# A change to a kernel

A Trainium2 kernel in raw Bass. Each change is traced through the code before it is run; then its result is given, and at the end why.

## The inputs

From the reference program:

~~~python
kernel_name = 'mk_conv_preact_d4_conv_nhwc32_r2_df3bb2'
~~~

The reference program's inputs, by name, type and shape:

~~~text
x: float32 [32, 32, 32, 32]
L0_conv_weight: float32 [1, 32, 32, 32, 32, 9]
L0_conv_bias_p: float32 [1, 32, 32, 32]
L0_conv_gamma: float32 [32]
L0_conv_beta: float32 [32]
L1_conv_weights: float32 [32, 32, 32, 32, 3, 3]
L2_conv_weight: float32 [1, 32, 32, 32, 32, 9]
L2_conv_bias_p: float32 [1, 32, 32, 32]
L2_conv_gamma: float32 [32]
L2_conv_beta: float32 [32]
L3_conv_weight: float32 [32, 32, 560, 32]
L3_conv_idx_a: int32 [496]
L3_conv_idx_b: int32 [496]
~~~

## The kernel

This version passes the check below. Parts that the changes do not touch are left out, as marked.

~~~python
from contextlib import ExitStack
import concourse.bass as bass
from concourse import mybir
F32 = mybir.dt.float32
F16 = mybir.dt.float16
BF16 = mybir.dt.bfloat16
I32 = mybir.dt.int32
ALU = mybir.AluOpType
ACT = mybir.ActivationFunctionType
X = mybir.AxisListType.X
P = 128
B = C = H = W = 32
G = 4
V = 32 // G
TAPS = 3
STATE = V * W * B
BLOCK = W * B
BLOCKS = 8
PIECES = 4
COLS = W // PIECES
CHUNKS = BLOCKS * PIECES
KINDS = 3
REACH = TAPS * C
CHUNK = KINDS * COLS * REACH
PIECE = COLS * B
ABS_DVE = 2048
SLOTS = 8
FIRST_SLOT = (0, 0, 4)
FRONT = 8
PE_SUMS = (((0, 3), (3, 6)), ((0, 4), (4, 8)))
DVE_SQUARES = 5
XSLOTS = 4
GN_COUNT = C * H * 2
BN_COUNT = B * H * W
GN_EPS = 1e-5
BN_EPS = 1e-5
HALF_SCALE = 1024.0
MASKS = 2
PAIRS = W * (W - 1) // 2
FEATS = 2 * W + PAIRS
PT = 4
TILED = PT * P
SQUARES = TILED - PAIRS
C4 = 4
NK = V * C // C4
POS = G * C4
FCOL = POS * B
PART = C * B
KPART = C // C4
GROUP = 4
NGROUP = NK // GROUP
WSLOTS = 4
WSTEP = PT * POS * W
HALF = GROUP // 2
GT = GROUP * PT
GCOLS = GROUP * C4 * B
OWN = G // 2 * C4 * W
STEP = WSTEP + OWN
HCOLS = HALF * C4 * B
ASLOTS = 2
BSLOTS = 4
FSLOTS = 8
LSLOTS = 3
TILES = NK * PT
PILED = 6
PHALF = PART // 2
def build(nc, x, w_conv, bias, gamma_beta, w_pairs, mats, sel_rows, sel_index, split, out):
    ctx = ExitStack()
    with ctx:
        def sb(name, shape, dt):
            return ctx.enter_context(nc.sbuf_tensor(name, shape, dt))
        def sem(name):
            return ctx.enter_context(nc.semaphore(name))
        def sems(name, n):
            return [sem(f"{name}{i}") for i in range(n)]
        state_a = sb("state_a", [P, STATE + BLOCK], F32)
        state_b = sb("state_b", [P, STATE + BLOCK], F32)
        wring = sb("wring", [P, SLOTS, CHUNK], F32)[:, :, :]
        signs = sb("signs", [P, PIECES, CHUNK], F16)[:, :, :]
        near = sb("near", [P, PIECES, PIECE], F32)[:, :, :]
        beyond = sb("beyond", [P, PIECES, PIECE], F32)[:, :, :]
        nothing = sb("nothing", [P, PIECE], F32)[:, :]
        xn_ring = sb("xn_ring", [P, XSLOTS, PIECE], F32)
        bias_sb = [sb(f"bias{m}", [P, BLOCKS * W], F32) for m in range(2)]
        gb_sb = sb("gb_sb", [P, 4], F32)
        mats_sb = sb("mats_sb", [P, 5, P], F32)
        same_half, everywhere, same_channel, same_pair, identity = (mats_sb[:, n, :] for n in range(5))
        stats = sb("stats", [P, 6, 512], F32)
        red = stats[:, 0:2, :]
        mean, rstd, tmp_a, tmp_b = (stats[:, n, :] for n in range(2, 6))
        MB = BLOCKS * B
        sums = stats[:, 0:2, :].rearrange("p s n -> p (s n)")
        sums_sq = state_a[:, STATE:STATE + BLOCK]
        abs_sums = sb("abs_sums", [P, 2 * CHUNKS], F32)
        row_sums = sb("row_sums", [P, BLOCKS * W], F32)
        square_sums = sb("square_sums", [P, 2 * BLOCKS], F32)
        abs_sum = sb("abs_sum", [P, 1], F32)
        sc = sb("sc", [P, 32], F32)
        relu_sums = sb("relu_sums", [P, BLOCKS], F32)
        sel = sb("sel", [P, TILED], F16)
        row_id = sb("row_id", [P, 1], F32)
        unused = sb("unused", [P, CHUNK - ABS_DVE], BF16)
        as_f32 = signs.rearrange("p s n -> p (s n)").bitcast(F32)
        rest = as_f32[:, CHUNK:CHUNK + PIECES * PIECE].rearrange("p (j n) -> p j n", j=PIECES)
        sq_row = as_f32[:, 3 * CHUNK // 2:3 * CHUNK // 2 + BLOCK].rearrange("p (h n) -> p h n", h=2)
        sq_out = stats[:, 0, :]
        sel_i = as_f32[:, 0:TILED].bitcast(I32)
        flat = wring.rearrange("p s n -> p (s n)")
        first = SLOTS // 2 * CHUNK
        wsteps = flat[:, first:first + WSLOTS * STEP].rearrange("p (s n) -> p s n", s=WSLOTS)
        own_x = flat[:, 0:2 * GCOLS].rearrange("p (u n) -> p u n", u=2)
        first = 2 * GCOLS
        parts = flat[:, first:first + 4 * PART].bitcast(F16).rearrange("p (s g n) -> p s g n", s=2, g=G)
        flat16 = signs.rearrange("p s n -> p (s n)")
        hi_lo = flat16[:, 0:4 * PART].rearrange("p (s k n) -> p s k n", s=2, k=2)
        ring = flat16[:, 4 * PART:4 * PART + GROUP * FCOL].rearrange("p (s n) -> p s n", s=GROUP)
        feats = state_b[:, 0:FSLOTS * FCOL].rearrange("p (s n) -> p s n", s=FSLOTS)
        left = state_b[:, FSLOTS * FCOL:(FSLOTS + LSLOTS) * FCOL].rearrange("p (s n) -> p s n", s=LSLOTS)
        BESIDE = (FSLOTS + LSLOTS) * FCOL
        xn = state_b[:, BESIDE:BESIDE + 2 * PART].rearrange("p (s n) -> p s n", s=2)
        psum = ctx.enter_context(nc.psum_tensor("psum", [P, 8, 512], F32))
        x_in = sems("x_in", BLOCKS)
        consts_in = sem("consts_in")
        mats_in = sem("mats_in")
        nothing_set = sem("nothing_set")
        sel_made = sem("sel_made")
        w_in = sems("w_in", SLOTS)
        signs_made = sem("signs_made")
        sums_cleared = sem("sums_cleared")
        abs_made = sem("abs_made")
        conv_done = sem("conv_done")
        piece_begun = sem("piece_begun")
        bank_free = sems("bank_free", 2)
        near_made = sem("near_made")
        beyond_in = sems("beyond_in", PIECES)
        rest_made = sem("rest_made")
        centred = sem("centred")
        xn_made = sem("xn_made")
        hi_made = sem("hi_made")
        front_made = sem("front_made")
        norm_made = sems("norm_made", 3)
        squares = sems("squares", 4)
        gn_red = sems("gn_red", 4)
        piled = sem("piled")
        gn_red_pool = sems("gn_red_pool", 2)
        halved = sem("halved")
        gn_acc = sems("gn_acc", 4)
        gn_sums = sems("gn_sums", 4)
        gn_ready = sems("gn_ready", 4)
        row_squared = sem("row_squared")
        row_summed = sem("row_summed")
        state_done = sems("state_done", 3)
        abs_red = sems("abs_red", 2)
        abs_total = sems("abs_total", 2)
        rows_summed = sem("rows_summed")
        rows_squared = sem("rows_squared")
        bn_sums_in = sems("bn_sums_in", 2)
        bn_sums = sems("bn_sums", 2)
        bn_affine = sems("bn_affine", 2)
        relu_made = sems("relu_made", 2)
        masks_made = sems("masks_made", 2)
        masked = sems("masked", 2)
        relu_red = sems("relu_red", 2)
        relu_total = sems("relu_total", 2)
        inverse = sem("inverse")
        root = sem("root")
# ... lines 167 to 177 left out
        half_in = sem("half_in")
        split_out = sems("split_out", V)
        parts_in = sems("parts_in", V)
        ring_made = sem("ring_made")
        pairs_in = sems("pairs_in", WSLOTS)
        step_begun = sem("step_begun")
        own_copied = sem("own_copied")
# ... lines 185 to 193 left out
        def blk(t, m):
            return t[:, m * BLOCK:(m + 1) * BLOCK]
        def rows_of(t, e):
            return t[:, e * 512:(e + 1) * 512]
        def normed(layer, m, j):
            aux = states[layer][1]
            first = (m + 1) * BLOCK + j * PIECE
            return aux[:, first:first + PIECE]
        def at(e):
            return (e % 2, e // 2) if e < FRONT else divmod(e, PIECES)
        def order(m, j):
            return 2 * j + m if m < 2 else PIECES * m + j
        def needed(n):
            m, j = divmod(n, PIECES)
            return order(min(m + 1, BLOCKS - 1), j)
        def slot(layer, n):
            return (n + FIRST_SLOT[layer]) % (PIECES if layer == 1 else SLOTS)
        def loads(layer, n):
            if layer == 0:
                return n // SLOTS + 1
            if layer == 1:
                return CHUNKS // SLOTS + n // PIECES + 1
            early = CHUNKS // SLOTS + (CHUNKS // PIECES if slot(2, n) < PIECES else 0)
            return early + n // SLOTS + 1
        def wait_normed(eng, layer, e):
            if layer == 1 and e < FRONT:
                eng.wait_ge(front_made, FRONT + e + 1)
            else:
                eng.wait_ge(norm_made[layer], e + 1 - (FRONT if layer == 1 else 0))
# ... lines 223 to 235 left out
        def halves(layer, e):
            m, j = at(e)
            return normed(layer, m, j).bitcast(F16).rearrange("p (k n) -> p k n", k=2)
        @block.sync
        def _(sp):
            def load_weights(layer, n):
                s = slot(layer, n)
                sp.dma_start(wring[:, s, :], w_conv[layer][n]).then_inc(w_in[s], 16)
            def load_pairs(k):
                sp.dma_start(wsteps[:, k % WSLOTS, :], w_pairs[k]).then_inc(pairs_in[k % WSLOTS], 16)
            def signed(n):
                sp.wait_ge(signs_made, n + 1)
                sp.wait_ge(abs_made, n + 1)
            for m in range(BLOCKS):
                sp.dma_start(blk(state_a, m), blk(x, m)).then_inc(x_in[m], 16)
                if m == 1:
                    sp.dma_start(mats_sb[:, :, :], mats).then_inc(mats_in, 16)
# ... lines 253 to 256 left out
            for n in range(CHUNKS):
                if n < PIECES:
                    signed(CHUNKS - SLOTS + n)
                else:
                    sp.wait_ge(conv_done, CHUNKS + n - PIECES + 1)
                load_weights(1, n)
                if n >= CHUNKS // 2 and n % PIECES == 0:
# ... lines 264 to 266 left out
            for n in range(PIECES, CHUNKS):
                if n < SLOTS:
                    sp.wait_ge(conv_done, 2 * CHUNKS - SLOTS + n + 1)
                else:
                    signed(CHUNKS + n - SLOTS)
# ... lines 272 to 276 left out
            def put_split(i):
                sp.wait_ge(hi_split, i + 1)
                sp.wait_ge(lo_split, i + 1)
                sp.dma_start(split[i].rearrange("k p n -> p k n"), hi_lo[:, i % 2, :, :]).then_inc(split_out[i], 16)
            def get_parts(i):
                sp.wait_ge(split_out[i], 16)
                if i >= 2:
                    sp.wait_ge(ring_made, (i - 1) * KPART)
                for side in range(2):
                    for k in range(2):
                        first = (2 * side + k) * W
                        sp.dma_start(parts[first:first + W, i % 2, :, :],
                                     split[i, k].rearrange("(g w) n -> w g n", g=G)).then_inc(parts_in[i], 16)
# ... lines 290 to 304 left out
            for k in range(NK):
# ... lines 306 to 313 left out
                if k % HALF == 1 and k > HALF:
                    done = k // HALF
                    sp.wait_ge(result_made, 2 + done)
                    cols = slice((done - 1) * HALF * C4 * B, done * HALF * C4 * B)
                    sp.dma_start(out[:, cols], state_a[:, cols]).then_inc(out_sem, 16)
            sp.wait_ge(result_made, 2 + 2 * NGROUP)
            cols = slice((2 * NGROUP - 1) * HALF * C4 * B, 2 * NGROUP * HALF * C4 * B)
            sp.dma_start(out[:, cols], state_a[:, cols]).then_inc(out_sem, 16)
            sp.wait_ge(out_sem, 16 * 2 * NGROUP)
        @block.gpsimd
        def _(pool):
# ... lines 325 to 329 left out
            def xn_of(layer, e, made):
                if layer != 1:
                    pool.wait_ge(norm_made[layer], e - XSLOTS + 1)
                sub, mul = normalise(pool, layer, e)
                sub().then_inc(centred, 1)
                centre[0] += 1
                pool.wait_ge(centred, centre[0])
                mul().then_inc(made, 1)
            def low_half(layer, e):
                pool.wait_ge(hi_made, CHUNKS * (layer // 2) + e + 1)
                hv = halves(layer, e)
                pool.tensor_tensor(hv[:, 1, :], xn_ring[:, e % XSLOTS, :], hv[:, 0, :], ALU.subtract).then_inc(norm_made[layer], 1)
            def copy_near(layer, n):
                m, j = divmod(n, PIECES)
                wait_normed(pool, layer, order(m, j))
                if n >= PIECES:
                    pool.wait_ge(conv_done, CHUNKS * layer + n - PIECES + 1)
                dst, src = near[:, j, :], normed(layer, m, j)
                if layer != 1:
                    dst, src = dst.bitcast(F16), src.bitcast(F16)
                pool.tensor_copy(dst, src).then_inc(near_made, 1)
            halvings = [0]
            def sum_squares(layer, m):
                pool.wait_ge(squares[layer], m + 1)
                sq = blk(states[layer][1], m)
                width = BLOCK // 2
                while width > B:
                    pool.tensor_tensor(sq[:, 0:width], sq[:, 0:width], sq[:, width:2 * width], ALU.add).then_inc(halved, 1)
                    halvings[0] += 1
                    pool.wait_ge(halved, halvings[0])
                    width //= 2
                pool.tensor_tensor(red[:, 1, m * B:(m + 1) * B], sq[:, 0:B], sq[:, B:2 * B], ALU.add).then_inc(gn_red_pool[layer], 1)
            for layer in range(3):
                if layer < 2:
# ... lines 364 to 378 left out
            def copy_ring(k):
                if k % (2 * GROUP) == 0 and k < NK:
                    pool.wait_ge(parts_in[k // GROUP // 2] if k else half_in, 16 * 2 * 2)
                if k == GROUP:
                    pool.wait_ge(parts_in[0], 16 * 2 * 2)
                if k >= GROUP:
                    pool.wait_ge(gathered, (k - GROUP + 1) * PT)
                pool.tensor_copy(ring[:, k % GROUP, :].rearrange("p (g n) -> p g n", g=G),
                                 parts[:, k // KPART % 2, :, k % KPART * C4 * B:(k % KPART + 1) * C4 * B]).then_inc(ring_made, 1)
# ... lines 388 to 400 left out
            for i in range(1, PILED):
                pool.wait_ge(squares[3], i + 1)
                if i > 1:
                    pool.wait_ge(piled, i - 1)
                pool.tensor_tensor(blk(state_b, 0), blk(state_b, 0), blk(state_b, i), ALU.add).then_inc(piled, 1)
            m_op, r_op = (t[:, 0:B].unsqueeze(1).to_broadcast([P, C, B]) for t in (mean, rstd))
            def normalise_part(i):
                if i >= 2:
                    pool.wait_ge(squared, 4 * G * (i - 1))
                    pool.wait_ge(hi_split, i - 1)
                    pool.wait_ge(lo_split, i - 1)
                    pool.wait_ge(own_copied, 4 * G * (i - 1))
                dst, src = (t.rearrange("p (c b) -> p c b", b=B) for t in (xn[:, i % 2, :], state_a[:, i * PART:(i + 1) * PART]))
                pool.tensor_tensor(dst, src, m_op, ALU.subtract).then_inc(part_centred, 1)
                pool.wait_ge(part_centred, i)
                pool.tensor_tensor(dst, dst, r_op, ALU.mult).then_inc(part_made, 1)
# ... lines 417 to 419 left out
            for grp in range(NGROUP):
# ... lines 421 to 425 left out
                copy_own(grp, 1)
                if grp % 2 and grp // 2 + 2 < V:
                    normalise_part(grp // 2 + 2)
            copy_ring(NK)
        CONSTS = 16 * 5
        @block.scalar
        def _(act):
            def take_root(out, inv, nth):
                act.wait_ge(inverse, nth)
                act.activation(out, inv, ACT.Sqrt).then_inc(root, 1)
            def square(layer):
                st, aux = states[layer]
                for m in range(BLOCKS):
                    if layer == 0:
                        act.wait_ge(x_in[m], 16)
                    else:
                        act.wait_ge(state_done[0], m + 1)
                    act.activation(blk(aux, m), blk(st, m), ACT.Square).then_inc(squares[layer], 1)
            def sign_of(layer, n):
                done = CHUNKS * (layer // 2) + n
                act.wait_ge(w_in[slot(layer, n)], 16 * loads(layer, n))
                if done:
                    act.wait_ge(signs_made, done)
                act.activation(unused[:, :], wring[:, slot(layer, n), ABS_DVE:], ACT.Abs, accum_out=abs_sums[:, CHUNKS + n:CHUNKS + n + 1])
                act.activation(signs[:, n % PIECES, :], wring[:, slot(layer, n), :], ACT.Sign).then_inc(signs_made, 1)
            def high_half(layer, e):
                if e < FRONT:
                    act.wait_ge(front_made, FRONT * layer + e + 1)
                else:
                    act.wait_ge(xn_made, (CHUNKS - FRONT) * (layer // 2) + e - FRONT + 1)
                act.activation(halves(layer, e)[:, 0, :], xn_ring[:, e % XSLOTS, :], ACT.Copy).then_inc(hi_made, 1)
            def load_beyond(layer, n):
                m, j = divmod(n, PIECES)
                wait_normed(act, layer, needed(n))
                for quad, other in ((0, m + 1), (G - 1, m - 1)):
                    q = slice(quad * C, (quad + 1) * C)
                    src = normed(layer, other, j)[q, :] if 0 <= other < BLOCKS else nothing[q, :]
                    act.dma_start(beyond[q, j, :], src).then_inc(beyond_in[j], 16)
            def used(layer, n):
                if n >= PIECES:
                    act.wait_ge(conv_done, CHUNKS * layer + n - PIECES + 1)
            def square_half(layer, e):
                m = layer // 2
                if e or m:
                    act.wait_ge(rows_squared, 2 * BLOCKS * m + e)
                act.wait_ge(bank_free[e % 2], 1 + BLOCKS * layer + e // 2 + 1)
                act.activation(sq_out, rows_of(states[layer][1], e), ACT.Square,
                               accum_out=square_sums[:, e:e + 1]).then_inc(rows_squared, 1)
            def square_row(e):
                act.wait_ge(bank_free[e % 2], 1 + BLOCKS + e // 2 + 1)
                if e >= 2:
                    act.wait_ge(row_summed, e - 1)
                act.activation(sq_row[:, e % 2, :], rows_of(state_b, e), ACT.Square).then_inc(row_squared, 1)
            act.wait_ge(nothing_set, 1)
            for layer in range(3):
                scratch = states[layer][1]
                if layer < 2:
                    square(layer)
                if layer == 0:
                    act.wait_ge(sums_cleared, 1)
                    act.wait_ge(sel_made, 1)
                if layer == 2:
                    act.wait_ge(conv_done, CHUNKS * 2)
                    act.wait_ge(row_summed, 2 * BLOCKS)
                if layer != 1:
                    for n in range(2):
                        sign_of(layer, n)
                width = MB if layer < 2 else 512
                take_root(rstd[:, 0:width], tmp_a[:, 0:width], (1, 3, 4)[layer])
                if layer == 1:
                    for n in range(CHUNKS):
                        m, j = divmod(n, PIECES)
                        used(1, n)
                        load_beyond(1, n)
                        act.activation(rest[:, j, :].rearrange("p (q h b) -> p q h b", q=2, b=B),
                                       state_a[:, 0:STATE].rearrange("p (q h b) -> p q h b", q=BLOCKS, b=B)
                                       [:, 2 * j:2 * j + 2, PIECES * m:PIECES * (m + 1), :], ACT.Copy).then_inc(rest_made, 1)
                        if n > PIECES and j in (1, 2):
                            square_row(2 * (m - 1) + j - 1)
                    for e in range(2 * BLOCKS - 2, 2 * BLOCKS):
                        square_row(e)
                    continue
                m2 = layer // 2
                ready = 0
                for n in range(CHUNKS):
                    upto = min(CHUNKS, needed(n) + 3)
                    for e in range(ready, upto):
                        high_half(layer, e)
                    ready = max(ready, upto)
                    used(layer, n)
                    load_beyond(layer, n)
                    if n >= 2:
                        sign_of(layer, n)
                    if n > PIECES and n % PIECES in (1, 2):
                        square_half(layer, 2 * (n // PIECES - 1) + n % PIECES - 1)
                for e in range(2 * BLOCKS - 2, 2 * BLOCKS):
                    square_half(layer, e)
                take_root(sc[:, 11:12], sc[:, 15:16], (2, 0, 5)[layer])
                for m in range(BLOCKS):
                    act.wait_ge(bn_affine[m2], m + 1)
                    act.activation(blk(scratch, m), blk(scratch, m), ACT.Relu,
                                   accum_out=relu_sums[:, m:m + 1]).then_inc(relu_made[m2], 1)
                for m in range(MASKS, BLOCKS):
                    act.wait_ge(relu_made[m2], m + 1)
                    act.activation(blk(scratch, m), blk(scratch, m), ACT.Sign).then_inc(masks_made[m2], 1)
            for i in range(V):
                act.wait_ge(transposed, i + 1)
                act.activation(blk(state_b, i), blk(state_a, i), ACT.Square).then_inc(squares[3], 1)
            take_root(rstd[:, 0:B], tmp_a[:, 0:B], 6)
            def high(i):
                act.wait_ge(part_made, i + 1)
                if i >= 2:
                    act.wait_ge(split_out[i - 2], 16)
                act.activation(hi_lo[:, i % 2, 0, :], xn[:, i % 2, :], ACT.Copy, scale=HALF_SCALE).then_inc(hi_split, 1)
            def square_own(grp, half, g):
                act.wait_ge(part_made, grp // 2 + 1)
                if grp:
                    act.wait_ge(own_used, GROUP * (grp - 1) + HALF * (half + 1))
                first = grp % 2 * GCOLS + half * HCOLS
                q = g % 2 * 2 * W + W
                act.activation(own_x[q:q + W, g // 2, half * HCOLS:(half + 1) * HCOLS],
                               xn[g * W:(g + 1) * W, grp // 2 % 2, first:first + HCOLS], ACT.Square).then_inc(squared, 1)
            act.wait_ge(half_made, 1)
            act.activation(hi_lo[:, 0, 0, 0:PHALF], xn[:, 0, 0:PHALF], ACT.Copy, scale=HALF_SCALE).then_inc(hi_half, 1)
            act.wait_ge(part_made, 1)
            act.activation(hi_lo[:, 0, 0, PHALF:PART], xn[:, 0, PHALF:PART], ACT.Copy, scale=HALF_SCALE).then_inc(hi_split, 1)
            for g in range(G):
                square_own(0, 0, g)
# ... lines 554 to 568 left out
        def _(dve):
            chain = [0]
            def link(ins):
                chain[0] += 1
                ins.then_inc(dve_chain, 1)
                dve.wait_ge(dve_chain, chain[0])
            def inverse_root(out, var, tmp, eps, nth):
                link(dve.tensor_scalar(var, var, eps, None, ALU.add))
                dve.reciprocal(tmp, var).then_inc(inverse, 1)
                dve.wait_ge(root, nth)
                link(dve.tensor_tensor(tmp, out, out, ALU.mult))
                link(dve.tensor_tensor(tmp, tmp, var, ALU.mult))
                link(dve.tensor_scalar(tmp, tmp, -0.5, 1.5, ALU.mult, ALU.add))
                link(dve.tensor_tensor(out, out, tmp, ALU.mult))
            dve.memset(sc[:, :], 0.0).then_inc(bank_free[0], 1)
            dve.memset(abs_sums[:, :], 0.0).then_inc(sums_cleared, 1)
            dve.memset(row_sums[:, 0:1], 0.0).then_inc(bank_free[1], 1)
            dve.memset(row_sums[:, 1:2], 0.0).then_inc(result_made, 2)
            dve.wait_ge(consts_in, CONSTS)
            dve.tensor_scalar(sel[:, :], sel_i, row_id[:, 0:1], None, ALU.is_equal).then_inc(sel_made, 1)
            def sum_rows(side, src, m, layer):
                dve.tensor_reduce(red[:, side, m * B:(m + 1) * B], blk(src, m).rearrange("p (h b) -> p b h", b=B), X,
                                  ALU.add).then_inc(gn_red[layer], 1)
            for layer in range(3):
                st, scratch = states[layer]
                if layer < 2:
                    for m in range(DVE_SQUARES):
                        dve.wait_ge(squares[layer], m + 1)
                        sum_rows(1, scratch, m, layer)
                    for m in range(PE_SUMS[layer][-1][1], BLOCKS):
                        dve.wait_ge(x_in[m], 16)
                        sum_rows(0, st, m, layer)
                dve.wait_ge(gn_sums[layer], 1)
                width = MB if layer < 2 else 512
                total, total_sq = psum[:, 4, 0:width], psum[:, 5, 0:width]
                mn, rs, ta, tb = (t[:, 0:width] for t in (mean, rstd, tmp_a, tmp_b))
                link(dve.tensor_scalar(mn, total, 1.0 / GN_COUNT, None, ALU.mult))
                link(dve.tensor_tensor(ta, mn, mn, ALU.mult))
                link(dve.scalar_tensor_tensor(tb, total_sq, 1.0 / GN_COUNT, ta, ALU.mult, ALU.subtract))
                inverse_root(rs, tb, ta, GN_EPS, (1, 3, 4)[layer])
                dve.tensor_scalar(rs, rs, 1.0 if layer == 1 else HALF_SCALE, None, ALU.mult).then_inc(gn_ready[layer], 1)
                dve.wait_ge(gn_ready[layer], 1)
                for e in range(FRONT):
                    if layer != 1 and e >= XSLOTS:
                        dve.wait_ge(norm_made[layer], e - XSLOTS + 1)
                    sub, mul = normalise(dve, layer, e)
                    link(sub())
                    mul().then_inc(front_made, 1)
                if layer == 1:
                    link(dve.memset(sums, 0.0))
                    link(dve.memset(sums_sq, 0.0))
                    for e in range(2 * BLOCKS):
                        m, h = divmod(e, 2)
                        cols = slice(h * 512, (h + 1) * 512)
                        dve.wait_ge(conv_done, CHUNKS + PIECES * m + 3 + h)
                        dve.transpose(rows_of(scratch, e).rearrange("p (w b) -> p w b", b=B),
                                      psum[:, h, :].rearrange("p (w o) -> p w o", o=C)).then_inc(bank_free[h], 1)
                        dve.wait_ge(bank_free[h], 1 + BLOCKS + m + 1)
                        link(dve.tensor_tensor(sums[:, cols], sums[:, cols], rows_of(scratch, e), ALU.add))
                        dve.wait_ge(row_squared, e + 1)
                        dve.tensor_tensor(sums_sq[:, cols], sums_sq[:, cols], sq_row[:, h, :], ALU.add).then_inc(row_summed, 1)
                        dve.wait_ge(row_summed, e + 1)
                    continue
                m2 = layer // 2
                bias_sq = tmp_b[:, 256:512]
                link(dve.tensor_tensor(bias_sq, bias_sb[m2][:, :], bias_sb[m2][:, :], ALU.mult))
                link(dve.tensor_reduce(sc[:, 16:17], bias_sb[m2][:, :], X, ALU.add))
                link(dve.tensor_reduce(sc[:, 17:18], bias_sq, X, ALU.add))
                def evacuate(e):
                    m, h = divmod(e, 2)
                    raw = rows_of(scratch, e).rearrange("p (w b) -> p w b", b=B)
                    dve.wait_ge(conv_done, CHUNKS * layer + PIECES * m + 3 + h)
                    dve.transpose(raw, psum[:, h, :].rearrange("p (w o) -> p w o", o=C)).then_inc(bank_free[h], 1)
                    dve.wait_ge(bank_free[h], 1 + BLOCKS * layer + m + 1)
                    dve.tensor_reduce(row_sums[:, e * 16:(e + 1) * 16], raw, X, ALU.add).then_inc(rows_summed, 1)
                for n in range(CHUNKS):
                    dve.wait_ge(w_in[slot(layer, n)], 16 * loads(layer, n))
                    if n == 0 and m2:
                        dve.wait_ge(abs_red[0], 1)
                    dve.tensor_reduce(abs_sums[:, n:n + 1], wring[:, slot(layer, n), 0:ABS_DVE],
                                      X, ALU.add, apply_absolute_value=True).then_inc(abs_made, 1)
                    if n % PIECES == 3:
                        evacuate(2 * (n // PIECES))
                    if n % PIECES == 0 and n:
                        evacuate(2 * (n // PIECES) - 1)
                evacuate(2 * BLOCKS - 1)
                dve.wait_ge(abs_made, CHUNKS * (m2 + 1))
                dve.wait_ge(signs_made, CHUNKS * (m2 + 1))
                dve.tensor_reduce(abs_sum[:, :], abs_sums[:, :], X, ALU.add).then_inc(abs_red[m2], 1)
                dve.wait_ge(rows_summed, 2 * BLOCKS * (m2 + 1))
                link(dve.tensor_tensor(bias_sq, row_sums[:, :], bias_sb[m2][:, :], ALU.mult))
                link(dve.tensor_reduce(sc[:, 18:19], bias_sq, X, ALU.add))
                link(dve.tensor_reduce(sc[:, 19:20], row_sums[:, :], X, ALU.add))
                dve.wait_ge(rows_squared, 2 * BLOCKS * (m2 + 1))
                link(dve.tensor_reduce(sc[:, 20:21], square_sums[:, :], X, ALU.add))
                link(dve.tensor_scalar(sc[:, 21:22], sc[:, 18:19], 2.0, None, ALU.mult))
                link(dve.tensor_scalar(sc[:, 22:24], sc[:, 16:18], float(B), None, ALU.mult))
                dve.wait_ge(abs_total[m2], 1)
                link(dve.tensor_scalar(sc[:, 0:1], psum[:, 4, 0:1], 1.0 / (P * CHUNKS * CHUNK) / HALF_SCALE, None, ALU.mult))
                link(dve.scalar_tensor_tensor(sc[:, 2:3], sc[:, 19:20], sc[:, 0:1], sc[:, 22:23], ALU.mult, ALU.add))
                link(dve.scalar_tensor_tensor(sc[:, 24:25], sc[:, 20:21], sc[:, 0:1], sc[:, 21:22], ALU.mult, ALU.add))
                dve.scalar_tensor_tensor(sc[:, 3:4], sc[:, 24:25], sc[:, 0:1], sc[:, 23:24], ALU.mult,
                                         ALU.add).then_inc(bn_sums_in[m2], 1)
                dve.wait_ge(bn_sums[m2], 1)
                link(dve.tensor_scalar(sc[:, 6:8], psum[:, 4, 8:10], 1.0 / BN_COUNT, None, ALU.mult))
                link(dve.tensor_tensor(sc[:, 8:9], sc[:, 6:7], sc[:, 6:7], ALU.mult))
                link(dve.tensor_tensor(sc[:, 10:11], sc[:, 7:8], sc[:, 8:9], ALU.subtract))
                inverse_root(sc[:, 11:12], sc[:, 10:11], sc[:, 15:16], BN_EPS, 2 + 3 * m2)
                link(dve.tensor_tensor(sc[:, 4:5], sc[:, 11:12], gb_sb[:, 2 * m2:2 * m2 + 1], ALU.mult))
                link(dve.tensor_tensor(sc[:, 12:13], sc[:, 4:5], sc[:, 6:7], ALU.mult))
                link(dve.tensor_tensor(sc[:, 5:6], gb_sb[:, 2 * m2 + 1:2 * m2 + 2], sc[:, 12:13], ALU.subtract))
                link(dve.tensor_tensor(sc[:, 25:26], sc[:, 4:5], sc[:, 0:1], ALU.mult))
                offset = tmp_b[:, 0:BLOCKS * W]
                link(dve.tensor_scalar(offset, bias_sb[m2][:, :], sc[:, 4:5], sc[:, 5:6], ALU.mult, ALU.add))
                for m in range(BLOCKS):
                    y = blk(scratch, m).rearrange("p (r b) -> p r b", b=B)
                    off = offset[:, m * W:(m + 1) * W].unsqueeze(2).to_broadcast([P, W, B])
                    dve.scalar_tensor_tensor(y, y, sc[:, 25:26], off, ALU.mult, ALU.add).then_inc(bn_affine[m2], 1)
                for m in range(MASKS):
                    dve.wait_ge(relu_made[m2], m + 1)
                    dve.tensor_scalar(blk(scratch, m), blk(scratch, m), 0.0, None, ALU.is_gt).then_inc(masked[m2], 1)
                dve.wait_ge(relu_made[m2], BLOCKS)
                dve.tensor_reduce(sc[:, 13:14], relu_sums[:, :], X, ALU.add).then_inc(relu_red[m2], 1)
                dve.wait_ge(relu_total[m2], 1)
                link(dve.tensor_scalar(sc[:, 14:15], psum[:, 4, 24:25], 1.0 / (BN_COUNT * C), None, ALU.mult))
                for m in range(BLOCKS):
# ... lines 695 to 698 left out
                    dve.scalar_tensor_tensor(blk(st, m), blk(scratch, m), sc[:, 14:15], blk(st, m),
                                             ALU.mult, ALU.add).then_inc(state_done[layer], 1)
                    if layer == 2:
                        dve.wait_ge(state_done[2], m + 1)
# ... lines 703 to 717 left out
            for half in range(2):
                cols = slice(half * PHALF, (half + 1) * PHALF)
                first, old = (t[:, cols].rearrange("p (c b) -> p c b", b=B) for t in (xn[:, 0, :], state_a[:, 0:PART]))
                link(dve.tensor_tensor(first, old, m_op, ALU.subtract))
                dve.tensor_tensor(first, first, r_op, ALU.mult).then_inc((half_made, part_made)[half], 1)
            def low_half_of(half):
                cols = slice(half * PHALF, (half + 1) * PHALF)
                dve.wait_ge((half_made, part_made)[half], 1)
                dve.wait_ge((hi_half, hi_split)[half], 1)
                dve.scalar_tensor_tensor(hi_lo[:, 0, 1, cols], xn[:, 0, cols], HALF_SCALE, hi_lo[:, 0, 0, cols],
                                         ALU.mult, ALU.subtract).then_inc((lo_half, lo_split)[half], 1)
            def low(i):
                dve.wait_ge(part_made, i + 1)
                dve.wait_ge(hi_split, i + 1)
                dve.scalar_tensor_tensor(hi_lo[:, i % 2, 1, :], xn[:, i % 2, :], HALF_SCALE, hi_lo[:, i % 2, 0, :],
                                         ALU.mult, ALU.subtract).then_inc(lo_split, 1)
            def add_result(half):
                dve.wait_ge(mixed, (half + 1) * HALF * PT)
                cols = slice(half * HALF * C4 * B, (half + 1) * HALF * C4 * B)
                dve.tensor_tensor(state_a[:, cols], psum[:, 6 + half % 2, 0:HALF * C4 * B], state_a[:, cols], ALU.add
                                  ).then_inc(result_made, 1)
            low_half_of(0)
            low_half_of(1)
            low(1)
            for n in range(TILES):
                grp, t = n // GT, n % GT
                if t == GT // 2 + 7 and grp % 2 and grp // 2 + 2 < V:
                    low(grp // 2 + 2)
                if n % (HALF * PT) == 3 and n > HALF * PT:
                    add_result(n // (HALF * PT) - 1)
                dve.wait_ge(left_made, n + 1)
                if n >= FSLOTS:
                    dve.wait_ge(mixed, n - FSLOTS + 1)
                dve.tensor_tensor(feats[:, n % FSLOTS, :], psum[:, ASLOTS + n % BSLOTS, :], left[:, n % LSLOTS, :],
                                  ALU.mult).then_inc(feats_made, 1)
            add_result(2 * NGROUP - 1)
        @block.tensor
        def _(pe):
            def conv(layer, it, j, started):
                binary = layer != 1
                pe.wait_ge(near_made, it * PIECES + (CHUNKS * layer + j + 1))
                pe.wait_ge(beyond_in[j], it * 32 + (32 * BLOCKS * layer + 32))
                if j < 2:
                    pe.wait_ge(bank_free[j], it + (BLOCKS * layer + 1))
                if binary:
                    pe.wait_ge(signs_made, it * PIECES + (CHUNKS * (layer // 2) + j + 1))
                    weights, here, there = signs, near.bitcast(F16), beyond.bitcast(F16)
                    here, there = (t.rearrange("p j (k s b) -> p j s k b", k=2, b=B) for t in (here, there))
                else:
                    pe.wait_ge(w_in[j], it * 16 + 16 * loads(1, j))
                    pe.wait_ge(rest_made, it * PIECES + (j + 1))
                    weights, here, there = wring, near, beyond
                    here, there = (t.rearrange("p j (s k b) -> p j s k b", k=1, b=B) for t in (here, there))
                pe.sem_inc(piece_begun, 1)
                weights = weights.rearrange("p n (l s r) -> p n l s r", l=KINDS, s=COLS)
                pairs = [(2, 0, 2, here), (0, 0, 2, here), (1, 2, 2, here), (2, 2, 2, here)]
                singles = [(0, 3, 1, there), (0, 2, 1, here), (1, 1, 1, here), (1, 0, 1, there)]
                for tiles in (pairs, singles):
                    for s in range(COLS):
                        col = j * COLS + s
                        lo, hi = max(col - 1, 0), min(col + 2, W)
                        spans = [(a, b) for a, b in ((lo, min(hi, W // 2)), (max(lo, W // 2), hi)) if a < b]
                        for k in range(2 if binary else 1):
                            for a, b in spans:
                                bank = a // (W // 2)
                                for g, (kind, quad, count, acts) in enumerate(tiles):
                                    q = slice(quad * C, (quad + count) * C)
                                    last = pe.matmul(psum[g * B:(g + 1) * B, bank, (a * C) % 512:(a * C) % 512 + (b - a) * C],
                                                     acts[q, j, s, k, :],
                                                     weights[q, j, kind, s, (a - col + 1) * C:(b - col + 1) * C],
                                                     start=(bank, g) not in started, stop=False, skip_group_check=True)
                                    started.add((bank, g))
                if not binary:
                    views = rest.rearrange("p j (q h b) -> p j q h b", q=2, b=B)
                    for q in range(2):
                        for g in range(G):
                            col = (2 * j + q) * P
                            last = pe.matmul(psum[g * B:(g + 1) * B, col // 512, col % 512:col % 512 + P], views[:, j, q, g, :],
                                             identity, start=False, stop=False, skip_group_check=True)
                last.then_inc(conv_done, 1)
            pe.wait_ge(mats_in, 16)
            for layer in range(3):
                if layer < 2:
                    by_h = state_a[:, 0:STATE].rearrange("p (m h b) -> p h m b", m=BLOCKS, b=B)
                    for first, end in PE_SUMS[layer]:
                        if layer:
                            pe.wait_ge(state_done[0], end)
                        for m in range(first, end) if layer == 0 else ():
                            pe.wait_ge(x_in[m], 16)
                        for h in range(H):
                            pe.matmul(psum[:, 4, first * B:end * B], same_half, by_h[:, h, first:end, :],
                                      start=(first == 0 and h == 0), stop=(h == H - 1), skip_group_check=True)
                    pe.wait_ge(gn_red[layer], DVE_SQUARES + BLOCKS - end)
                    pe.wait_ge(gn_red_pool[layer], BLOCKS - DVE_SQUARES)
                    if end < BLOCKS:
                        pe.matmul(psum[:, 4, end * B:MB], same_half, red[:, 0, end * B:MB], start=False, stop=True,
                                  skip_group_check=True)
                if layer < 2:
                    last = pe.matmul(psum[:, 5, 0:MB], same_half, red[:, 1, 0:MB], start=True, stop=True)
                else:
                    pe.wait_ge(row_summed, 2 * BLOCKS)
                    for side, total in enumerate((sums, sums_sq)):
                        by_t = total.rearrange("p (q t b) -> p q t b", t=2, b=B)
                        for t in range(2):
                            last = pe.matmul(psum[:, 4 + side, :], everywhere, by_t[:, :, t, :], start=(t == 0), stop=(t == 1))
                last.then_inc(gn_sums[layer], 1)
                with pe.Fori(0, BLOCKS) as it:
                    started = set()
                    for j in range(PIECES):
                        conv(layer, it, j, started)
                if layer == 1:
                    continue
                m = layer // 2
                pe.wait_ge(abs_red[m], 1)
                pe.matmul(psum[:, 4, 0:1], everywhere, abs_sum[:, :], start=True, stop=True).then_inc(abs_total[m], 1)
                pe.wait_ge(bn_sums_in[m], 1)
                pe.matmul(psum[:, 4, 8:10], same_channel, sc[:, 2:4], start=True, stop=True).then_inc(bn_sums[m], 1)
                pe.wait_ge(relu_red[m], 1)
                pe.matmul(psum[:, 4, 24:25], everywhere, sc[:, 13:14], start=True, stop=True).then_inc(relu_total[m], 1)
            def squares_of(i):
                for h in range(2):
                    last = pe.matmul(psum[:, 5, :], same_pair, state_b[:, (2 * i + h) * 512:(2 * i + h + 1) * 512],
                                     start=(i == 0 and h == 0), stop=(i == V - 2 and h == 1))
                return last
            for i in range(V):
                pe.wait_ge(transposed, i + 1)
                for h in range(2):
                    last = pe.matmul(psum[:, 4, :], same_pair, state_a[:, (2 * i + h) * 512:(2 * i + h + 1) * 512],
                                     start=(i == 0 and h == 0), stop=(i == V - 1 and h == 1))
                if i == V - 1:
                    last.then_inc(gn_acc[3], 1)
                if i == PILED:
                    pe.wait_ge(piled, PILED - 1)
# ... lines 851 to 854 left out
            pe.wait_ge(gn_red[3], 1)
            pe.matmul(psum[:, 6, 0:B], same_pair, red[:, 1, 0:B], start=True, stop=True).then_inc(gn_sums[3], 1)
            pe.wait_ge(sel_made, 1)
            def gather(j, t):
                if t % PT == 0:
                    pe.wait_ge(ring_made, j * GROUP + (t // PT + 1))
                for side in range(2):
                    half = slice(side * 2 * W, (side + 1) * 2 * W)
                    bank = (0, ASLOTS)[side] + t % (ASLOTS, BSLOTS)[side]
                    last = pe.matmul(psum[:, bank, :], sel[half, t % PT * P:(t % PT + 1) * P],
                                     ring[half, t // PT, :], start=True, stop=True)
                last.then_inc(gathered, 1)
            def own_terms(s):
                w = wsteps[:, s, WSTEP:STEP].rearrange("p (u c o) -> p u c o", u=2, c=C4)
                for c in range(C4):
                    n = s * C4 + c
                    col = (s % HALF * C4 + c) * B
                    for g in range(G):
                        q = slice(g % 2 * 2 * W, (g % 2 + 1) * 2 * W)
                        last = pe.matmul(psum[g * W:(g + 1) * W, 6 + s // HALF, col:col + B], w[q, g // 2, c, :],
                                         own_x[q, g // 2, n * B:(n + 1) * B],
                                         start=(s % HALF == 0 and c == 0), stop=False, skip_group_check=True)
                last.then_inc(own_used, 1)
            def mix(j, t):
                s = t // PT
                pe.wait_ge(feats_made, j * GT + (t + 1))
                wt = wsteps[:, s, 0:WSTEP].rearrange("p (t c g o) -> p t c g o", t=PT, c=C4, g=G)
                f = feats[:, t % FSLOTS, :].rearrange("p (g c b) -> p g c b", g=G, c=C4)
                for c in range(C4):
                    for g in range(G):
                        col = (s % HALF * C4 + c) * B
                        last = pe.matmul(psum[g * W:(g + 1) * W, 6 + s // HALF, col:col + B], wt[:, t % PT, c, g, :],
                                         f[:, g, c, :], start=False, stop=(t % (HALF * PT) == HALF * PT - 1),
                                         skip_group_check=True)
                last.then_inc(mixed, 1)
            def group(j):
                for t in range(GT):
# ... lines 892 to 913 left out
    row = np.zeros((BLOCKS, KINDS, G), int)
    tap = np.zeros((KINDS, G), int)
    for kind, quad, out_row, k in ((0, 0, 1, 0), (0, 1, 1, 1), (0, 2, 1, 2), (0, 3, 0, 0),
                                   (1, 0, 3, 2), (1, 1, 2, 0), (1, 2, 2, 1), (1, 3, 2, 2),
                                   (2, 0, 0, 1), (2, 1, 0, 2), (2, 2, 3, 0), (2, 3, 3, 1)):
        row[:, kind, quad] = PIECES * m + out_row
        tap[kind, quad] = k
    col = np.arange(W)[:, None] + np.arange(TAPS) - 1
    col_tap = np.broadcast_to(TAPS - 1 - np.arange(TAPS), (W, TAPS)).copy()
    col[0, 0], col_tap[0, 0] = 0, 0
# ... lines 924 to 928 left out
def _rearranged(np, inputs):
# ... lines 930 to 937 left out
    gb = np.stack([np.tile(inputs[n], G) for n in
# ... lines 939 to 952 left out
    row = (np.arange(P) % W).astype(np.float32)[:, None]
    return {"x": xs, "w0": w0, "w1": w1, "w2": w2, "b0": b0, "b2": b2, "gb": gb, "pairs3": pairs3,
            "mats": mats, "row": row, "index": index}
def kernel(**inputs):
# ... lines 957 to 962 left out
    a = {k: nc.dram_tensor(f"in_{k}", v.shape, mybir.dt.from_np(v.dtype), kind="ExternalInput").ap()
         for k, v in arrays.items()}
    split = nc.dram_tensor("split", (V, 2, P, PART), F16, kind="Internal").ap()
    out = nc.dram_tensor("out_0", (P, STATE), F32, kind="ExternalOutput").ap()
# ... lines 967 to 972 left out
~~~

## The check

Each version is built for the chip and then run in the instruction-level simulator with its race detector on. The run must end, and the outputs must be finite and agree with the reference within bounds. A version can fail by a data race, a semaphore race, a deadlock, NaN or inf, wrong values, a read of memory that it has not written, or a refusal by the build. The simulator fills memory that was never written with NaN and refuses most reads of bytes that still belong to an earlier tile.

## Change 1, to the kernel above

~~~diff
--- before.py
+++ after.py
@@ -24,6 +24,7 @@
 CHUNK = KINDS * COLS * REACH
 PIECE = COLS * B
 ABS_DVE = 2048
+TURN = 2
 SLOTS = 8
 FIRST_SLOT = (0, 0, 4)
 FRONT = 8
@@ -101,7 +102,7 @@
         row_id = sb("row_id", [P, 1], F32)
         unused = sb("unused", [P, CHUNK - ABS_DVE], BF16)
         as_f32 = signs.rearrange("p s n -> p (s n)").bitcast(F32)
-        rest = as_f32[:, CHUNK:CHUNK + PIECES * PIECE].rearrange("p (j n) -> p j n", j=PIECES)
+        rest = as_f32[:, CHUNK:CHUNK + BLOCK].rearrange("p (q h b) -> p q h b", q=BLOCKS, b=B)
         sq_row = as_f32[:, 3 * CHUNK // 2:3 * CHUNK // 2 + BLOCK].rearrange("p (h n) -> p h n", h=2)
         sq_out = stats[:, 0, :]
         sel_i = as_f32[:, 0:TILED].bitcast(I32)
@@ -134,6 +135,7 @@
         near_made = sem("near_made")
         beyond_in = sems("beyond_in", PIECES)
         rest_made = sem("rest_made")
+        rest_added = sems("rest_added", 2)
         centred = sem("centred")
         xn_made = sem("xn_made")
         hi_made = sem("hi_made")
@@ -472,7 +474,7 @@
                 act.activation(sq_out, rows_of(states[layer][1], e), ACT.Square,
                                accum_out=square_sums[:, e:e + 1]).then_inc(rows_squared, 1)
             def square_row(e):
-                act.wait_ge(bank_free[e % 2], 1 + BLOCKS + e // 2 + 1)
+                act.wait_ge(rest_added[e % 2], 1 + e // 2 + 1)
                 if e >= 2:
                     act.wait_ge(row_summed, e - 1)
                 act.activation(sq_row[:, e % 2, :], rows_of(state_b, e), ACT.Square).then_inc(row_squared, 1)
@@ -497,9 +499,11 @@
                         m, j = divmod(n, PIECES)
                         used(1, n)
                         load_beyond(1, n)
-                        act.activation(rest[:, j, :].rearrange("p (q h b) -> p q h b", q=2, b=B),
-                                       state_a[:, 0:STATE].rearrange("p (q h b) -> p q h b", q=BLOCKS, b=B)
-                                       [:, 2 * j:2 * j + 2, PIECES * m:PIECES * (m + 1), :], ACT.Copy).then_inc(rest_made, 1)
+                        if j == 1:
+                            if m:
+                                act.wait_ge(conv_done, CHUNKS + PIECES * (m - 1) + TURN + 1)
+                            act.activation(rest, state_a[:, 0:STATE].rearrange("p (q h b) -> p q h b", q=BLOCKS, b=B)
+                                           [:, :, PIECES * m:PIECES * (m + 1), :], ACT.Copy).then_inc(rest_made, 1)
                         if n > PIECES and j in (1, 2):
                             square_row(2 * (m - 1) + j - 1)
                     for e in range(2 * BLOCKS - 2, 2 * BLOCKS):
@@ -617,6 +621,8 @@
                 if layer == 1:
                     link(dve.memset(sums, 0.0))
                     link(dve.memset(sums_sq, 0.0))
+                    for h in range(2):
+                        dve.memset(sc[:, 30 + h:31 + h], 0.0).then_inc(rest_added[h], 1)
                     for e in range(2 * BLOCKS):
                         m, h = divmod(e, 2)
                         cols = slice(h * 512, (h + 1) * 512)
@@ -624,6 +630,11 @@
                         dve.transpose(rows_of(scratch, e).rearrange("p (w b) -> p w b", b=B),
                                       psum[:, h, :].rearrange("p (w o) -> p w o", o=C)).then_inc(bank_free[h], 1)
                         dve.wait_ge(bank_free[h], 1 + BLOCKS + m + 1)
+                        here = rows_of(scratch, e).rearrange("p (q g b) -> p q g b", g=G, b=B)
+                        half = slice(h * PIECES * B, (h + 1) * PIECES * B)
+                        dve.tensor_tensor(here, psum[:, 2:2 + G, half].rearrange("p g (q b) -> p q g b", b=B), here,
+                                          ALU.add).then_inc(rest_added[h], 1)
+                        dve.wait_ge(rest_added[h], 1 + m + 1)
                         link(dve.tensor_tensor(sums[:, cols], sums[:, cols], rows_of(scratch, e), ALU.add))
                         dve.wait_ge(row_squared, e + 1)
                         dve.tensor_tensor(sums_sq[:, cols], sums_sq[:, cols], sq_row[:, h, :], ALU.add).then_inc(row_summed, 1)
@@ -765,7 +776,10 @@
                     here, there = (t.rearrange("p j (k s b) -> p j s k b", k=2, b=B) for t in (here, there))
                 else:
                     pe.wait_ge(w_in[j], it * 16 + 16 * loads(1, j))
-                    pe.wait_ge(rest_made, it * PIECES + (j + 1))
+                    if j == TURN:
+                        pe.wait_ge(rest_made, it + 1)
+                        for h in range(2):
+                            pe.wait_ge(rest_added[h], it + 1)
                     weights, here, there = wring, near, beyond
                     here, there = (t.rearrange("p j (s k b) -> p j s k b", k=1, b=B) for t in (here, there))
                 pe.sem_inc(piece_begun, 1)
@@ -787,13 +801,13 @@
                                                      weights[q, j, kind, s, (a - col + 1) * C:(b - col + 1) * C],
                                                      start=(bank, g) not in started, stop=False, skip_group_check=True)
                                     started.add((bank, g))
-                if not binary:
-                    views = rest.rearrange("p j (q h b) -> p j q h b", q=2, b=B)
-                    for q in range(2):
-                        for g in range(G):
-                            col = (2 * j + q) * P
-                            last = pe.matmul(psum[g * B:(g + 1) * B, col // 512, col % 512:col % 512 + P], views[:, j, q, g, :],
-                                             identity, start=False, stop=False, skip_group_check=True)
+                if not binary and j == TURN:
+                    for d in range(G):
+                        for quad in range(G):
+                            h = (quad + d) % G
+                            q = slice(quad * C, (quad + 1) * C)
+                            last = pe.matmul(psum[h * C:(h + 1) * C, 2 + quad, 0:BLOCKS * B], identity[q, q], rest[q, :, h, :],
+                                             start=True, stop=True, skip_group_check=True)
                 last.then_inc(conv_done, 1)
             pe.wait_ge(mats_in, 16)
             for layer in range(3):
~~~

### Trace

1. The hunks in the diff's order:
 - `TURN = 2`: a constant.
 - `rest`: fp32 elements CHUNK..CHUNK+BLOCK inside `signs`, now shaped [P, 8, 4, 32].
 - `rest_added`: two new semaphores.
 - `square_row`: its wait moves from `bank_free` to `rest_added`.
 - ACT: one copy per block into `rest` at j == 1, with a `conv_done` wait.
 - DVE: two memsets of `sc` columns 30 and 31, each incrementing `rest_added[h]`.
 - DVE: after each transpose, an add of PSUM banks 2 to 5 into `rows_of(scratch, e)`.
 - PE: the `rest_made` wait only at TURN, with count it+1, plus waits on both `rest_added`.
 - PE: the eight matmuls per piece into banks 0 and 1 become sixteen matmuls at TURN into banks 2 to 5.

2. Space of `rest`. CHUNK = 3*8*96 = 2304. Old size 4*256 = 1024; new size BLOCK = 1024. It covers 2304..3328, and `sq_row` starts at 3456. Nothing moves. The rearrange gives h = 1024/(8*32) = 4, and the source `[:, :, 4m:4m+4, :]` is [P, 8, 4, 32]. The shapes agree.

3. Do the values land in the right place? Old product: with `views` stationary and `identity` moving, partition 32g+b, column 128Q + 32*quad + c receives rest[32*quad+c, Q, g, b]. The 32x32 transposes put that at scratch partition 32g+c, column (4Q+quad)*32+b, split into halves of 512. New product: `identity[q, q]` stationary, `rest[q, :, h, :]` moving, so partition 32h+c, bank 2+quad, column 32Q+b holds rest[32*quad+c, Q, h, b]. The DVE view of `here` is (q g b), so column (4q+g)*32+b. Its PSUM operand at half h takes columns 128h..128h+128, rearranged to q, g, b with g the bank. For h=1, q=2, g=3: Q=6, bank 5, columns 192..224; destination is column 11*32 of the second half, which is w = 27 = 4*6+3. This matches the old position.

4. Operand legality. Each matmul has K = 32 from partition 32*quad for both operands, M = 32 at output partition 32h, and N = 256 fp32 (1 KiB, half a bank). The DVE add has one PSUM input and one SBUF input, three free dims (steps 32, 512, 1 in PSUM), fp32, and an SBUF output. The Trainium skill's PSUM page allows at most one tensor input from PSUM, which is met, and its advanced details say that one instruction may read several banks.

5. Do different row tiles meet in one bank? Row tile `quad` writes only bank 2+quad. With d = 0 the pairs (quad, h) are (0,0), (1,1), (2,2), (3,3); with d = 1, (0,1), (1,2), (2,3), (3,0). A bank never sees a second row tile among the sixteen, so the collision rule for row tiles is not touched. Each output has its own bank and quadrant, so `start=True` clears no other group's bits. Conv products stay in banks 0 and 1.

6. Removing the old matmuls leaves banks 0 and 1 with conv products only; `started` is filled by those. `last` is set in the conv loop for j = 0, 1, 3 and by the final identity product for j = 2. PE matmuls complete in order, so `conv_done` at j = 2 covers conv and `rest` products alike.

7. Banks 4 and 5 hold the group-norm totals at the start of layer 1. Could PE at it = 0, j = 2 overwrite them before they are read? PE waits for `rest_added[h]` at 1. Those increments come from memsets issued after `link(dve.memset(sums, 0.0))`, and the total reads were themselves linked earlier. The reads are complete. Layer 2 writes banks 4 and 5 only after `pe.wait_ge(row_summed, 2 * BLOCKS)`, which follows the last add by its own wait.

8. Counts of `rest_added[h]`: memset 1, then one per block. After block m the value is m+2.
 - PE at it = 0 needs 1, at it = 4 needs 5 (block 3's add, 3+2), at it = 7 needs 8 (block 6's add). Both halves are checked.
 - DVE waits `1 + m + 1` after its add. Equal.
 - `square_row(e)` waits 1 + e//2 + 1: e = 0 needs 2, e = 9 needs 6, e = 15 needs 9. Block 7 gives 9.
 All increments come from DVE, each followed by a wait before the next add. The two memsets use separate semaphores.

9. Is the in-place add ordered? The transpose increments `bank_free[h]`; DVE waits `1 + BLOCKS + m + 1` before the add. The add's completion is awaited before `sums` reads the row. In `square_row`, ACT reads `state_b` only after `rest_added`. PE, released earlier by `bank_free`, touches only the PSUM bank. The PSUM operand for e = 2m needs `conv_done` at 32+4m+3, exactly the TURN increment.

10. `rest` reuse. At block m, j = 1, `used` proves only 32+4(m-1)+2. Is the prior reader finished? The new line waits for `CHUNKS + PIECES * (m - 1) + TURN + 1`; for m = 1 that is 35, the third piece of block 0, whose last matmul reads `rest`. Block 7 waits for 59. For m = 0, the previous content is layer 0 signs; ACT has already waited through `bn_affine`, behind every layer 0 conv. PE reads after `rest_made` at it+1, one increment per block: 1, ..., 8. Layer 2's signs follow `conv_done` at 64. The copy reads `state_a` 0..STATE, complete since `square(1)` waited for all eight `state_done[0]`; `sums_sq` lies beyond STATE.

11. Can the waits close a cycle? Take m = 1. PE at j = 2 needs `rest_added[1]` = 2, the add for e = 1. DVE reaches it after e = 0, which needs `row_squared` = 1 from `square_row(0)`, issued by ACT at n = 5. ACT there needs `conv_done` 34 for `used`, 35 for the copy, then `rest_added[0]` = 2, all available from block 0. `square_row(0)` releases DVE; e = 1 needs `conv_done` 36, the end of block 0. ACT at n = 6 issues the beyond load that PE's j = 2 needs before `square_row(1)`. Both arrive without PE's j = 2.

12. The same at m = 7: `square_row(12)` at n = 29 needs `rest_added[0]` = 8 (block 6) and `row_summed` 11; e = 13 needs `conv_done` 60. PE's j = 2 then proceeds, and j = 3 needs the n = 31 load, which follows `square_row(13)` at n = 30, itself needing only block 6. `square_row(14)` and `square_row(15)` follow the loop and are released by block 7's adds. No cycle.

13. `sc` columns 30 and 31 have no other printed user; the highest otherwise is 25. The layer tuple and parts of the sync and Pool programs are left out; no printed line there waits on `rest_made`.

14. Weighing: the riskiest new access is the sixteen matmuls into banks 2 to 5, against the totals and the previous block's adds. It closes with `pe.wait_ge(rest_added[h], it + 1)` for both h. The overwrite of `rest` closes with the TURN wait. Placement of values matches the old product. The forecast is a pass, with residual doubt in the four-dimensional PSUM operand and the unprinted lines.

Verdict before the run: it passes the check (chance of passing: 87 in 100).

### Result

The version passed the check. It also gave the right result on a Trainium2 chip.

## Why change 1 passed

A near version failed with a data race:

~~~text
PsumBankConflict: PSUM bank conflict (core 0): PE WRITE(psum) and the earlier PE WRITE(psum) both use PSUM bank 2, partitions 0-31, and nothing orders them: the earlier instruction is PE instruction #4623 and engine PE is only synchronized with PE instructions through #4486. PSUM collision: two Tensor Engine matmuls from different row tiles (stationary operands at SBUF partitions 0 and 32, tiling mode 32x32) write the same PSUM bank quadrant (partitions 0-31 and 0-31) without ordering. The PE array runs different row tiles of one tiling mode concurrently; on trn2 this is NRT error 1004 (PSUM_COLLISION) at 4 or more fp32 columns per matmul and silently wrong sums at 1-2 columns.
[cut]
~~~

From that version to this one (the hunks that bear on the fault; 5 others are left out):

~~~diff
--- before.py
+++ after.py
@@ -630,5 +631,8 @@
                                       psum[:, h, :].rearrange("p (w o) -> p w o", o=C)).then_inc(bank_free[h], 1)
                         dve.wait_ge(bank_free[h], 1 + BLOCKS + m + 1)
-                        dve.tensor_tensor(rows_of(scratch, e), psum[:, 2 + h, :], rows_of(scratch, e), ALU.add).then_inc(rest_added[h], 1)
+                        here = rows_of(scratch, e).rearrange("p (q g b) -> p q g b", g=G, b=B)
+                        half = slice(h * PIECES * B, (h + 1) * PIECES * B)
+                        dve.tensor_tensor(here, psum[:, 2:2 + G, half].rearrange("p g (q b) -> p q g b", b=B), here,
+                                          ALU.add).then_inc(rest_added[h], 1)
                         dve.wait_ge(rest_added[h], 1 + m + 1)
                         link(dve.tensor_tensor(sums[:, cols], sums[:, cols], rows_of(scratch, e), ALU.add))
@@ -795,16 +802,11 @@
                                                      start=(bank, g) not in started, stop=False, skip_group_check=True)
                                     started.add((bank, g))
-                if not binary:
-                    if j % 2:
-                        half = j // 2
-                        pe.wait_ge(rest_added[half], it + 1)
-                        pe.sem_inc(piece_begun, 1)
-                        rows = rest[:, 2 * half:2 * half + 2, :].rearrange("p j (q h b) -> p (j q) h b", q=2, b=B)
-                        turned = psum[:, 2 + half, :].rearrange("p (q g b) -> p q g b", q=G, b=B)
+                if not binary and j == TURN:
+                    for d in range(G):
                         for quad in range(G):
-                            for h in range(G):
-                                q = slice(quad * C, (quad + 1) * C)
-                                last = pe.matmul(turned[h * C:(h + 1) * C, :, quad, :], identity[q, q], rows[q, :, h, :],
-                                                 start=(quad == 0), stop=(quad == G - 1), skip_group_check=True)
+                            h = (quad + d) % G
+                            q = slice(quad * C, (quad + 1) * C)
+                            last = pe.matmul(psum[h * C:(h + 1) * C, 2 + quad, 0:BLOCKS * B], identity[q, q], rest[q, :, h, :],
+                                             start=True, stop=True, skip_group_check=True)
                 last.then_inc(conv_done, 1)
             pe.wait_ge(mats_in, 16)
~~~

The easiest place to break was the group of sixteen K = 32 matmuls. Their stationary operand `identity[q, q]` starts at SBUF partition 32*quad, so they use four row tiles.

The output `psum[h * C:(h + 1) * C, 2 + quad, 0:BLOCKS * B]` ties the bank to `quad`. Banks 2 to 5 therefore each receive one row tile, for every h.

The near version wrote `turned[h * C:(h + 1) * C, :, quad, :]` inside `psum[:, 2 + half, :]`, so all four row tiles shared one bank. At h = 0, quad 0 and quad 1 both write bank 2, partitions 0-31, with stationary operands at partitions 0 and 32. The message names that bank, those partitions and those starts; half = 0 is the likely source. Their columns differ, but that does not help.

The deciding rule is in the message and on the Trainium skill's PSUM page: different row tiles may not access one bank at the same time, and issue order on the tensor queue is not enough. The DVE add follows the new layout by reading `psum[:, 2:2 + G, half]`. Reuse of the banks across blocks is held by `pe.wait_ge(rest_added[h], it + 1)` for both h.

The trace in hindsight. The forecast was right. Step 5 decided it: one row tile per bank, which is the near version's fault avoided.

Step 13 is false in "have no other printed user": `dve.memset(sc[:, :], 0.0)` at the start writes all 32 columns, 30 and 31 included. It is harmless here: an earlier write on the same engine, with DVE's `link` waits between the two.

Step 8 is loose in "each followed by a wait before the next add": a DVE wait on `rest_added[h]` follows each of the 16 adds, not the two memsets. The first DVE wait on `rest_added[h]` is for 2, after block 0's add.

The other counts recompute. The result settles step 14's doubts about the operand with several PSUM banks and the left-out lines. Steps 12 and 13 lean partly on left-out programs.

To carry over. When a change splits TensorE work into K = 32 matmuls whose operands start at different SBUF partitions, list row tile, bank and output quadrant for each. Give row tiles of one tiling mode that write the same output quadrant a bank each, or order them with a wait or an explicit drain, since disjoint columns and queue order do not protect a bank quadrant that they share.
